# A change to a kernel

A Trainium2 kernel in raw Bass. Each change is traced through the code before it is run; then its result is given, and at the end why.

## The inputs

The reference program's inputs, by name, type and shape:

~~~text
dense_ctx: float32 [512, 16]
ids: int32 [512, 32]
tbl_0: float32 [125000, 32]
tbl_1: float32 [1250, 32]
tbl_2: float32 [12500, 32]
tbl_3: float32 [12500, 32]
tbl_4: float32 [12500, 32]
tbl_5: float32 [12500, 32]
tbl_6: float32 [1250, 32]
tbl_7: float32 [1250, 32]
tbl_8: float32 [125000, 32]
tbl_9: float32 [1000, 32]
tbl_10: float32 [1250, 32]
tbl_11: float32 [1250, 32]
tbl_12: float32 [1000, 32]
tbl_13: float32 [125000, 32]
tbl_14: float32 [125000, 32]
tbl_15: float32 [125000, 32]
tbl_16: float32 [1250, 32]
tbl_17: float32 [1250, 32]
tbl_18: float32 [125000, 32]
tbl_19: float32 [125000, 32]
tbl_20: float32 [1250, 32]
tbl_21: float32 [12500, 32]
tbl_22: float32 [1000, 32]
tbl_23: float32 [12500, 32]
tbl_24: float32 [12500, 32]
tbl_25: float32 [1250, 32]
tbl_26: float32 [1000, 32]
tbl_27: float32 [1000, 32]
tbl_28: float32 [1000, 32]
tbl_29: float32 [1250, 32]
tbl_30: float32 [1000, 32]
tbl_31: float32 [1000, 32]
W_top1: float32 [272, 512]
b_top1: float32 [512]
W_top2: float32 [512, 256]
b_top2: float32 [256]
W_top3: float32 [256, 1]
L0_rec_filter_0: float32 [1, 1024, 128]
L0_rec_filter_1: float32 [1, 4096, 128]
~~~

## The kernel

This version passes the check below.

~~~python
from contextlib import ExitStack
import concourse.bass as bass
from concourse import mybir
FP32 = mybir.dt.float32
FP32R = mybir.dt.float32r
INT32 = mybir.dt.int32
ALU = mybir.AluOpType
ACT = mybir.ActivationFunctionType
B, F, D = 512, 32, 32
N1 = N2 = 128
DENSE, H1, H2 = 16, 512, 256
P = 128
BLOCKS = B // P
DC = 4
COLS = DC * P
CPB = D // DC
CHUNKS = BLOCKS * CPB
HG = COLS // N2
GROUPS = F // HG
EACH = GROUPS // 2
SLOTS = DC * GROUPS
SHIFTS = F // 2
COPIES = P // F
UNROLL = 2
CPAIRS = DC // 2
TREE = 3
TOTALS = 4
DVE_PAIR = {0: 1, 4: 0, 8: 2, 12: 3, 16: 4}
PAIR_ORDER = list(DVE_PAIR.values())
PE_PRODUCT = {8: 1, 14: 2, 18: 3, 20: 0, 22: 4}
PRODUCT_ORDER = list(PE_PRODUCT.values())
ACT_HIGH16, DVE_LOW16 = 9, 12
ACT_HIGH, DVE_LOW, DVE_SUM = 25, 28, 0
ACT_X0 = 17
ACT_TURN, PE_TURN, ACT_TURNED = 4, 8, 13
DVE_Z1_HALF, DVE_Z1, DVE_Z2, PE_Z2, ACT_Z2 = 8, 12, 16, 22, 25
STEPS = 5
def dlrm_tower(nc, ids, tables, w0_ab, w0_ba, w0_half, w1, w_top1, b_top1, w_top2, b_top2, w_top3, dense_t,
               identity, parity, x0_dram, out):
    ctx = ExitStack()
    with ctx:
        def sb(name, shape, dt=FP32):
            return ctx.enter_context(nc.sbuf_tensor(name, shape, dt))
        def sem(name):
            return ctx.enter_context(nc.semaphore(name))
        ident = sb("ident", [P, P])
        ids_sb = sb("ids_sb", [P, BLOCKS, F], INT32)
        ids_next = sb("ids_next", [P, F], INT32)
        rows_next = sb("rows_next", [P, F, D])
        rows = sb("rows", [P, BLOCKS, F, D])
        x0 = [sb(f"x0_{i}", [P, F, DC]) for i in range(2)]
        turn_in = sb("turn_in", [P, DC * F])
        turned = sb("turned", [P, P])
        x4 = [sb(f"x4_{i}", [P, COLS]) for i in range(2)]
        shifts = [sb(f"shifts_{i}", [P, STEPS, COLS]) for i in range(2)]
        pair = [sb(f"pair_{i}", [P, COLS]) for i in range(3)]
        pair16 = sb("pair16", [P, COLS])
        pair16_hl = sb("pair16_hl", [P, COLS], FP32R)
        w0_sb = sb("w0_sb", [P, STEPS - 1, N1])
        w0_t = sb("w0_t", [P, STEPS - 1, N1])
        w0_half_sb = sb("w0_half_sb", [P, N1])
        w0_half_r = sb("w0_half_r", [P, N1], FP32R)
        w0_half_hl = sb("w0_half_hl", [P, N1], FP32R)
        parity_sb = sb("parity_sb", [P, 2])
        w1_sb = sb("w1_sb", [P, F, N2])
        w1_high = sb("w1_high", [P, F * N2], FP32R)
        w1_low = sb("w1_low", [P, F * N2], FP32R)
        cur_high = [sb(f"cur_high_{i}", [P, COLS], FP32R) for i in range(2)]
        cur_low = [sb(f"cur_low_{i}", [P, COLS], FP32R) for i in range(2)]
        sum1 = sb("sum1", [P, BLOCKS, DC, P])
        acc = sb("acc", [P, 4, 2, N2])
        parts = [[sb(f"parts_{i}{j}", [P, EACH * HG * N2]) for j in range(2)] for i in range(2)]
        half = sb("half", [P, 1024 + 512])
        left = [sb(f"left_{i}", [P, 2, 2, N2]) for i in range(TOTALS)]
        total = sb("total", [P, 2, N2])
        sum2 = sb("sum2", [P, BLOCKS, 2, N2])
        z2_rows = sb("z2_rows", [P, BLOCKS, N2])
        wt1 = sb("wt1", [P, 2, H1])
        wt1_dense = sb("wt1_dense", [DENSE, H1])
        wt2 = sb("wt2", [P, H1 // P, H2])
        wt3 = sb("wt3", [P, H2 // P])
        bt1 = sb("bt1", [P, H1 // P])
        bt2 = sb("bt2", [P, H2 // P])
        dense_sb = sb("dense_sb", [DENSE, B])
        z1 = sb("z1", [P, B])
        z1_half = sb("z1_half", [P, BLOCKS, 2, P])
        z2 = sb("z2", [P, B])
        free = w1_sb[:].rearrange("p h n -> p (h n)")
        a1 = free[:, 0:H1 // P * B].rearrange("p (k b) -> p k b", b=B)
        a2 = free[:, H1 // P * B:(H1 + H2) // P * B].rearrange("p (k b) -> p k b", b=B)
        y_sb = sb("y_sb", [1, B])
        bank = [ctx.enter_context(nc.psum_tensor(f"bank{i}", [P, COLS], FP32)) for i in range(8)]
        dve_bank, act_bank, cur_bank, turn_bank = bank[0:4], bank[4:6], bank[6], bank[7]
        a1_bank, a2_bank, y_bank = [cur_bank, act_bank[0], act_bank[1], dve_bank[0]], dve_bank[1:3], dve_bank[3]
        ids_in = sem("ids_in")
        w1_in = sem("w1_in")
        w0_in = sem("w0_in")
        top_in = sem("top_in")
        zeroed = sem("zeroed")
        w1_high_done = sem("w1_high_done")
        w1_low_done = sem("w1_low_done")
        w0_done = sem("w0_done")
        w0_half_high = sem("w0_half_high")
        gathered = sem("gathered")
        ids_moved = sem("ids_moved")
        rows_ready = sem("rows_ready")
        x0_ready = sem("x0_ready")
        turn_ready = sem("turn_ready")
        transposed = sem("transposed")
        turned_ready = sem("turned_ready")
        written = sem("written")
        loaded = sem("loaded")
        paired = sem("paired")
        high16 = sem("high16")
        low16 = sem("low16")
        multiplied = sem("multiplied")
        cur_high_ready = sem("cur_high_ready")
        cur_low_ready = sem("cur_low_ready")
        summed = sem("summed")
        for_dve = sem("for_dve")
        for_act = sem("for_act")
        mac = sem("mac")
        act_prod = sem("act_prod")
        tree = sem("tree")
        left_free = sem("left_free")
        folded = sem("folded")
        last_tree = sem("last_tree")
        z1_step = sem("z1_step")
        z2_step = sem("z2_step")
        z2_turned = sem("z2_turned")
        z2_ready = sem("z2_ready")
        top_product = sem("top_product")
        top_relu = sem("top_relu")
        y_ready = sem("y_ready")
        y_out = sem("y_out")
        block = ctx.enter_context(nc.Block())
        MACS = HG * EACH
        PAIRS = CHUNKS * CPAIRS
        WRITES, LOADS = 2, 1 + STEPS
        def wait(eng, semaphore, value):
            if not isinstance(value, int) or value > 0:
                eng.wait_ge(semaphore, value)
        def block_of(chunk):
            if isinstance(chunk, int):
                return chunk // CPB
            return (chunk >> (CPB.bit_length() - 1)).with_bounds(min_val=0, max_val=BLOCKS - 1)
        def in_block(chunk):
            if isinstance(chunk, int):
                return chunk % CPB
            return (chunk & (CPB - 1)).with_bounds(min_val=0, max_val=CPB - 1)
        def products_before(chunk, step):
            return (chunk - 1) * STEPS + PRODUCT_ORDER.index(step) + 1
        def body_loop(eng, body):
            body(0, True, False)
            with eng.Fori(1, CHUNKS // UNROLL - 1) as turn:
                body(turn * UNROLL, False, False)
            body(CHUNKS - UNROLL, False, True)
        @block.sync
        def _(sp):
            sp.dma_start(ids_sb[:], ids.rearrange("(k p) f -> p k f", p=P)).then_inc(ids_in, 16)
            sp.dma_start(ident[:], identity).then_inc(w0_in, 16)
            sp.dma_start(w0_sb[:], w0_ab).then_inc(w0_in, 16)
            sp.dma_start(w0_t[:], w0_ba).then_inc(w0_in, 16)
            sp.dma_start(w0_half_sb[:], w0_half).then_inc(w0_in, 16)
            sp.dma_start(parity_sb[:], parity).then_inc(w0_in, 16)
            sp.dma_start(w1_sb[:], w1.rearrange("(h m) n -> m h n", h=F)).then_inc(w1_in, 16)
            sp.dma_start(wt1[:], w_top1[0:2 * P, :].rearrange("(k p) n -> p k n", p=P)).then_inc(top_in, 16)
            sp.dma_start(wt1_dense[:], w_top1[2 * P:, :]).then_inc(top_in, 16)
            sp.dma_start(wt2[:], w_top2.rearrange("(k p) n -> p k n", p=P)).then_inc(top_in, 16)
            sp.dma_start(wt3[:], w_top3).then_inc(top_in, 16)
            sp.dma_start(bt1[:], b_top1).then_inc(top_in, 16)
            sp.dma_start(bt2[:], b_top2).then_inc(top_in, 16)
            sp.dma_start(dense_sb[:], dense_t).then_inc(top_in, 16)
            def shift_through_dram(c, u):
                sp.wait_ge(turned_ready, c + 1)
                wait(sp, loaded, (c - 1) * (LOADS * 16))
                to = x0_dram[u]
                for first_field, fields in ((0, F), (F, SHIFTS)):
                    if first_field > 0:
                        wait(sp, paired, (c - 1) * STEPS)
                    sp.dma_start(to[first_field:first_field + fields, :].rearrange("f (d b) -> (f d) b", d=DC),
                                 turned[0:fields * DC, :]).then_inc(written, 16)
                sp.wait_ge(written, (c + 1) * (WRITES * 16))
                def load(dst, first_field, field_step):
                    src = bass.AP(to.tensor, to.offset + first_field * COLS,
                                  [[COLS, F], [field_step * COLS, COPIES], [1, COLS]])
                    sp.dma_start(dst, src).then_inc(loaded, 16)
                load(x4[u][:], 0, 0)
                load(shifts[u][:, 0, :], SHIFTS, 0)
                for step in range(1, STEPS):
                    load(shifts[u][:, step, :], (step - 1) * COPIES, 1)
            shift_through_dram(0, 0)
            shift_through_dram(1, 1)
            def body(first_chunk, first, last):
                for u in range(UNROLL):
                    if not last:
                        shift_through_dram(first_chunk + u + 2, u)
            body_loop(sp, body)
            sp.wait_ge(y_ready, 1)
            sp.dma_start(out.rearrange("b o -> o b"), y_sb[:]).then_inc(y_out, 16)
            sp.wait_ge(y_out, 16)
        @block.gpsimd
        def _(pool):
            pool.wait_ge(ids_in, 16)
            for f in range(F):
                nc.gpsimd.indirect_dma_start(
                    out=rows[:, 0, f, :], out_offset=None, in_=tables[f],
                    in_offset=bass.IndirectOffsetOnAxis(ids_sb[:, 0, f:f + 1], 0)).then_inc(gathered, 16)
            def sum_parts(pair_no, t):
                tile = pair_no * 2 + t % 2
                src, width, at = parts[t // 2 % 2][t % 2], EACH * HG * N2 // 2, 0
                if t % 2 == 0:
                    pool.wait_ge(act_prod, (pair_no + 1) * (2 * EACH))
                    pool.wait_ge(mac, (pair_no + 1) * (2 * MACS))
                for level in range(TREE):
                    if level > 0:
                        pool.wait_ge(tree, tile * TREE + level)
                    if level == TREE - 1:
                        dst = left[t // 2 % TOTALS][:, t % 2, :, :].rearrange("p l n -> p (l n)")
                        pool.wait_ge(left_free, pair_no + 1)
                    else:
                        dst = half[:, at:at + width]
                    nc.gpsimd.tensor_tensor(dst, src[:, 0:width], src[:, width:2 * width],
                                            ALU.add).then_inc(tree, 1)
                    src, at, width = dst, at + width, width // 2
            tiles = CPB * DC
            rows_at = tiles - 2 * DC - 3
            EARLY = F * (tiles - 1 - rows_at) // tiles
            late = {t: [] for t in range(tiles)}
            for f in range(EARLY, F):
                late[(f - EARLY) * (rows_at - 1) // (F - EARLY)].append(f)
            for f in range(EARLY):
                late[rows_at + 1 + f * (tiles - 1 - rows_at) // EARLY].append(f)
            def gather(f):
                nc.gpsimd.indirect_dma_start(
                    out=rows_next[:, f, :], out_offset=None, in_=tables[f],
                    in_offset=bass.IndirectOffsetOnAxis(ids_next[:, f:f + 1], 0)).then_inc(gathered, 16)
            def fetch_ids(k):
                nc.gpsimd.tensor_copy(ids_next[:], ids_sb[:, bass.ds(k, 1), :].rearrange(
                    "p o f -> p (o f)")).then_inc(ids_moved, 1)
                pool.wait_ge(ids_moved, k)
            def block_body(k, next_block, one_after):
                for t in range(tiles if next_block else tiles - 1):
                    sum_parts(k * (tiles // 2) + t // 2, t)
                    if next_block and t == rows_at:
                        pool.wait_ge(gathered, (k + 2) * (F * 16))
                        nc.gpsimd.tensor_copy(
                            rows[:, bass.ds(k + 1, 1), :, :].rearrange("p o f d -> p (o f d)"),
                            rows_next[:].rearrange("p f d -> p (f d)")).then_inc(rows_ready, 1)
                        if one_after:
                            fetch_ids(k + 2)
                            pool.wait_ge(rows_ready, k + 2)
                    if (next_block and t < rows_at) or (one_after and t > rows_at):
                        for f in late[t]:
                            gather(f)
            pool.wait_ge(gathered, F * 16)
            nc.gpsimd.memset(half[:, 0:1], 0.0).then_inc(rows_ready, 1)
            fetch_ids(1)
            for f in range(EARLY):
                gather(f)
            with pool.Fori(0, BLOCKS - 2) as k:
                block_body(k, True, True)
            block_body(BLOCKS - 2, True, False)
            block_body(BLOCKS - 1, False, False)
        def rows_of(c):
            return rows[:, bass.ds(block_of(c), 1), :, bass.ds(in_block(c) * DC, DC)].rearrange("p o f d -> p (o f) d")
        def act_x0_waits(act, c):
            wait(act, act_prod, (c - 1) * (2 * EACH * CPAIRS))
            wait(act, mac, (c - 1) * (2 * MACS * CPAIRS))
        def act_x0(act, c, u):
            nc.scalar.copy(x0[u][:], rows_of(c)).then_inc(x0_ready, 1)
        def act_turn_waits(act, c):
            act.wait_ge(rows_ready, block_of(c) + 1)
            wait(act, transposed, c)
        def act_turn(act, c):
            nc.scalar.copy(turn_in[:].rearrange("p (f d) -> p f d", d=DC), rows_of(c)).then_inc(turn_ready, 1)
        def act_turned(act, c):
            act.wait_ge(transposed, c + 1)
            wait(act, written, c * (WRITES * 16))
            nc.scalar.copy(turned[:], turn_bank[:, 0:P]).then_inc(turned_ready, 1)
        def act_high16(act, c):
            act.wait_ge(paired, c * STEPS + PAIR_ORDER.index(0) + 1)
            wait(act, multiplied, products_before(c, 0))
            nc.scalar.copy(pair16_hl[:], pair16[:]).then_inc(high16, 1)
        def act_high(act, c, u):
            act.wait_ge(multiplied, (c + 1) * STEPS)
            wait(act, for_dve, (c - 1) * (2 * EACH * CPAIRS))
            nc.scalar.activation(cur_high[u][:], cur_bank[:], ACT.Relu).then_inc(cur_high_ready, 1)
        @block.scalar
        def _(act):
            act.wait_ge(w0_in, 5 * 16)
            nc.scalar.copy(w0_half_r[:], w0_half_sb[:]).then_inc(w0_half_high, 1)
            act.wait_ge(w1_in, 16)
            nc.scalar.copy(w1_high[:], w1_sb[:].rearrange("m h n -> m (h n)")).then_inc(w1_high_done, 1)
            act_turn_waits(act, 0)
            act_turn(act, 0)
            act_turned(act, 0)
            act_turn_waits(act, 1)
            act_turn(act, 1)
            act_turned(act, 1)
            act_x0(act, 0, 0)
            act_high16(act, 0)
            act_high(act, 0, 0)
            def body(first_chunk, first, last):
                for u in range(UNROLL):
                    c = first_chunk + u
                    for q in range(CPAIRS):
                        pair_no = c * CPAIRS + q
                        if q == 0:
                            act.wait_ge(x0_ready, c + 1)
                        wait(act, tree, (pair_no - 2) * (2 * TREE) + TREE + 1)
                        for e in range(EACH):
                            for ab in range(2):
                                slot = q * 2 * GROUPS + 4 * e + ab
                                if slot == ACT_X0 and not (last and u == UNROLL - 1):
                                    act_x0_waits(act, c + 1)
                                if slot == ACT_TURN and not last:
                                    act_turn_waits(act, c + 2)
                                act.wait_ge(for_act, (pair_no * EACH + e) * 2 + ab + 1)
                                for i in range(HG):
                                    h, at = 2 * e * HG + i, (e * HG + i) * N2
                                    ins = nc.scalar.activation(
                                        parts[q][ab][:, at:at + N2], act_bank[ab][:, i * N2:(i + 1) * N2],
                                        ACT.Copy, scale=x0[u][:, h, 2 * q + ab:2 * q + ab + 1])
                                ins.then_inc(act_prod, 1)
                                if slot == ACT_X0 and not (last and u == UNROLL - 1):
                                    act_x0(act, c + 1, 1 - u)
                                if slot == ACT_HIGH16 and not (last and u == UNROLL - 1):
                                    act_high16(act, c + 1)
                                if slot == ACT_HIGH and not (last and u == UNROLL - 1):
                                    act_high(act, c + 1, 1 - u)
                                if slot == ACT_TURN and not last:
                                    act_turn(act, c + 2)
                                if slot == ACT_TURNED and not last:
                                    act_turned(act, c + 2)
                                if slot == ACT_Z2 and last and u == UNROLL - 1:
                                    act.wait_ge(z2_turned, 1)
                                    nc.scalar.copy(z2[:, 0:B - P], turn_bank[:, 0:B - P]).then_inc(z2_ready, 1)
            body_loop(act, body)
            act.wait_ge(z2_turned, 2)
            nc.scalar.copy(z2[:, B - P:], turn_bank[:, B - P:]).then_inc(z2_ready, 1)
            act.wait_ge(top_in, 7 * 16)
            for i in range(H1 // P):
                act.wait_ge(top_product, i + 1)
                nc.scalar.activation(a1[:, i, :], a1_bank[i][:], ACT.Relu,
                                     bias=bt1[:, i:i + 1]).then_inc(top_relu, 1)
            for i in range(H2 // P):
                act.wait_ge(top_product, H1 // P + i + 1)
                nc.scalar.activation(a2[:, i, :], a2_bank[i][:], ACT.Relu,
                                     bias=bt2[:, i:i + 1]).then_inc(top_relu, 1)
            act.wait_ge(top_product, H1 // P + H2 // P + 1)
            nc.scalar.copy(y_sb[:], y_bank[0:1, :]).then_inc(y_ready, 1)
        def dve_pair(dve, c, u, step):
            dve.wait_ge(loaded, (c + 1) * (LOADS * 16))
            if step == 0:
                wait(dve, low16, c)
                wait(dve, high16, c)
                dst = pair16
            else:
                before = products_before(c + 1, 1) if step == 4 else products_before(c, {1: 4}.get(step, step))
                wait(dve, multiplied, before)
                dst = pair[step % 3]
            nc.vector.tensor_tensor(dst[:], shifts[u][:, step, :], x4[u][:], ALU.mult).then_inc(paired, 1)
        def dve_low16(dve, c):
            dve.wait_ge(high16, c + 1)
            nc.vector.tensor_tensor(pair16_hl[P // 2:, :], pair16[P // 2:, :], pair16_hl[P // 2:, :].bitcast(FP32),
                                    ALU.subtract).then_inc(low16, 1)
        def dve_low(dve, c, u):
            dve.wait_ge(cur_high_ready, c + 1)
            wait(dve, for_dve, (c - 1) * (2 * EACH * CPAIRS))
            nc.vector.scalar_tensor_tensor(
                out=cur_low[u][:], in0=cur_bank[:], scalar=0.0, in1=cur_high[u][:].bitcast(FP32),
                op0=ALU.max, op1=ALU.subtract).then_inc(cur_low_ready, 1)
        def dve_sum(dve, c):
            s1 = sum1[:, bass.ds(block_of(c), 1), :, :].rearrange("p o d b -> p (o d b)")
            wait(dve, summed, c)
            nc.vector.scalar_tensor_tensor(
                out=s1, in0=cur_bank[:], scalar=0.0, in1=s1, op0=ALU.max, op1=ALU.add).then_inc(summed, 1)
        def dve_z2(dve, first_block, end_block):
            dve.wait_ge(folded, end_block * (PAIRS // BLOCKS))
            n = slice(first_block, end_block)
            nc.vector.tensor_tensor(z2_rows[:, n, :], sum2[:, n, 0, :], sum2[:, n, 1, :], ALU.add).then_inc(z2_step, 1)
        def dve_fold(dve, pair_no, q4, k, tree_steps=None):
            dve.wait_ge(tree, (pair_no + 1) * (2 * TREE) if tree_steps is None else tree_steps)
            wait(dve, folded, pair_no)
            nc.vector.tensor_tensor(total[:], left[q4][:, :, 0, :], left[q4][:, :, 1, :],
                                    ALU.add).then_inc(left_free, 1)
            dve.wait_ge(left_free, pair_no + TOTALS + 1)
            s2 = sum2[:, bass.ds(k, 1), :, :].rearrange("p o t n -> p (o t n)")
            nc.vector.scalar_tensor_tensor(
                out=s2, in0=total[:].rearrange("p t n -> p (t n)"), scalar=0.0, in1=s2, op0=ALU.max,
                op1=ALU.add).then_inc(folded, 1)
        @block.vector
        def _(dve):
            nc.vector.memset(sum1[:], 0.0).then_inc(zeroed, 1)
            nc.vector.memset(sum2[:], 0.0).then_inc(zeroed, 1)
            nc.vector.memset(total[:], 0.0).then_inc(left_free, TOTALS)
            dve.wait_ge(w0_in, 5 * 16)
            nc.vector.tensor_tensor(w0_sb[:], w0_sb[:], w0_t[:], ALU.add).then_inc(w0_done, 1)
            dve.wait_ge(w0_half_high, 1)
            dve.wait_ge(w0_done, 1)
            nc.vector.tensor_scalar(w0_t[:, 0, :], w0_half_sb[:], parity_sb[:, 0:1], None, ALU.mult).then_inc(w0_done, 1)
            dve.wait_ge(w0_done, 2)
            nc.vector.scalar_tensor_tensor(
                out=w0_half_hl[:], in0=w0_half_r[:].bitcast(FP32), scalar=parity_sb[:, 1:2], in1=w0_t[:, 0, :],
                op0=ALU.mult, op1=ALU.add).then_inc(w0_done, 1)
            dve.wait_ge(w1_high_done, 1)
            nc.vector.tensor_tensor(w1_low[:], w1_sb[:].rearrange("m h n -> m (h n)"), w1_high[:].bitcast(FP32),
                                    ALU.subtract).then_inc(w1_low_done, 1)
            dve.wait_ge(zeroed, 2)
            for step in PAIR_ORDER:
                dve_pair(dve, 0, 0, step)
                if step == PAIR_ORDER[3]:
                    dve_low16(dve, 0)
            dve_low(dve, 0, 0)
            def body(first_chunk, first, last):
                for u in range(UNROLL):
                    c = first_chunk + u
                    for q in range(CPAIRS):
                        pair_no = c * CPAIRS + q
                        for e in range(EACH):
                            slot = q * 2 * GROUPS + 4 * e
                            if slot == DVE_SUM:
                                dve_sum(dve, c)
                            if e == (3, 1)[q] and not (first and u == 0):
                                dve_fold(dve, pair_no - CPAIRS, (u - 1) * CPAIRS % 4 + q, block_of(c - 1))
                            if not (last and u == UNROLL - 1):
                                if slot == DVE_LOW16:
                                    dve_low16(dve, c + 1)
                                if slot in DVE_PAIR:
                                    dve_pair(dve, c + 1, 1 - u, DVE_PAIR[slot])
                                if slot == DVE_LOW:
                                    dve_low(dve, c + 1, 1 - u)
                            elif slot == DVE_Z1_HALF:
                                dve.wait_ge(summed, CHUNKS)
                                nc.vector.tensor_tensor(z1_half[:], sum1[:, :, 0:2, :], sum1[:, :, 2:4, :],
                                                        ALU.add).then_inc(z1_step, 1)
                            elif slot == DVE_Z1:
                                dve.wait_ge(z1_step, 1)
                                nc.vector.tensor_tensor(z1[:].rearrange("p (k b) -> p k b", k=BLOCKS),
                                                        z1_half[:, :, 0, :], z1_half[:, :, 1, :],
                                                        ALU.add).then_inc(z1_step, 1)
                            elif slot == DVE_Z2:
                                dve_z2(dve, 0, BLOCKS - 1)
                            dve.wait_ge(for_dve, (pair_no * EACH + e + 1) * 2)
                            for n in range(e * HG, (e + 1) * HG):
                                for ab in range(2):
                                    i, h = n % HG, (2 * e + 1) * HG + n % HG
                                    before = dst = acc[:, u * CPAIRS + q, ab, :]
                                    if n == 0:
                                        before = parts[q][ab][:, 0:N2]
                                        dve.wait_ge(act_prod, pair_no * (2 * EACH) + ab + 1)
                                    else:
                                        dve.wait_ge(mac, pair_no * (2 * MACS) + 2 * n + ab - 1)
                                    if n == MACS - 1:
                                        dst = parts[q][ab][:, 0:N2]
                                    nc.vector.scalar_tensor_tensor(
                                        out=dst, in0=dve_bank[e % 2 * 2 + ab][:, i * N2:(i + 1) * N2],
                                        scalar=x0[u][:, h, 2 * q + ab:2 * q + ab + 1], in1=before, op0=ALU.mult,
                                        op1=ALU.add).then_inc(mac, 1)
            body_loop(dve, body)
            dve.wait_ge(act_prod, PAIRS * (2 * EACH))
            src, width = parts[CPAIRS - 1][1], EACH * HG * N2 // 2
            for level in range(TREE):
                if level == 0:
                    dve.wait_ge(mac, PAIRS * (2 * MACS))
                else:
                    dve.wait_ge(last_tree, level)
                dst = src[:, 0:width]
                if level == TREE - 1:
                    dst = left[(PAIRS - 1) % TOTALS][:, 1, :, :].rearrange("p l n -> p (l n)")
                nc.vector.tensor_tensor(dst, src[:, 0:width], src[:, width:2 * width], ALU.add).then_inc(last_tree, 1)
                width //= 2
                if level == 0:
                    dve_fold(dve, PAIRS - 2, (PAIRS - 2) % TOTALS, BLOCKS - 1)
            dve.wait_ge(last_tree, TREE)
            dve_fold(dve, PAIRS - 1, (PAIRS - 1) % TOTALS, BLOCKS - 1, tree_steps=PAIRS * (2 * TREE) - TREE)
            dve_z2(dve, BLOCKS - 1, BLOCKS)
        def pe_turn(pe, c):
            pe.wait_ge(turn_ready, c + 1)
            wait(pe, turned_ready, c)
            nc.tensor.transpose(turn_bank[:, 0:P], turn_in[:], ident[:]).then_inc(transposed, 1)
        def pe_product(pe, c, step):
            if step == PRODUCT_ORDER[0]:
                wait(pe, summed, c)
            if step == 0:
                pe.wait_ge(low16, c + 1)
                ins = nc.tensor.matmul(cur_bank[:], w0_half_hl[:], pair16_hl[:], start=False, stop=False)
            else:
                pe.wait_ge(paired, c * STEPS + PAIR_ORDER.index(step) + 1)
                ins = nc.tensor.matmul(cur_bank[:], w0_sb[:, step - 1, :], pair[step % 3][:],
                                       start=step == PRODUCT_ORDER[0], stop=step == PRODUCT_ORDER[-1])
            ins.then_inc(multiplied, 1)
        def pe_z2(pe, first_block, end_block):
            pe.wait_ge(z2_step, 1 if first_block == 0 else 2)
            for k in range(first_block, end_block):
                last = nc.tensor.transpose(turn_bank[:, k * P:(k + 1) * P], z2_rows[:, k, :], ident[:])
            last.then_inc(z2_turned, 1)
        @block.tensor
        def _(pe):
            pe.wait_ge(w0_in, 5 * 16)
            pe_turn(pe, 0)
            pe_turn(pe, 1)
            pe.wait_ge(w0_done, 3)
            for step in PRODUCT_ORDER:
                pe_product(pe, 0, step)
            pe.wait_ge(w1_low_done, 1)
            def body(first_chunk, first, last):
                for u in range(UNROLL):
                    c = first_chunk + u
                    for q in range(CPAIRS):
                        pair_no = c * CPAIRS + q
                        for g in range(GROUPS):
                            e = g // 2
                            for ab in range(2):
                                if g % 2 == 0:
                                    dst, ready = act_bank[ab], for_act
                                    wait(pe, act_prod, (pair_no * EACH + e - 1) * 2 + ab + 1)
                                else:
                                    dst, ready = dve_bank[e % 2 * 2 + ab], for_dve
                                    wait(pe, mac, (pair_no * EACH + e - 1) * (2 * HG))
                                t = 2 * q + ab
                                cols, fields = slice(t * P, (t + 1) * P), slice(g * COLS, (g + 1) * COLS)
                                slot = q * 2 * GROUPS + 2 * g + ab
                                if slot == 0:
                                    pe.wait_ge(cur_high_ready, c + 1)
                                nc.tensor.matmul(dst[:], cur_high[u][:, cols], w1_high[:, fields],
                                                 start=True, stop=False)
                                nc.tensor.matmul(dst[:], cur_high[u][:, cols], w1_low[:, fields],
                                                 start=False, stop=False)
                                if slot == 0:
                                    pe.wait_ge(cur_low_ready, c + 1)
                                nc.tensor.matmul(dst[:], cur_low[u][:, cols], w1_high[:, fields],
                                                 start=False, stop=True).then_inc(ready, 1)
                                if slot in PE_PRODUCT and not (last and u == UNROLL - 1):
                                    pe_product(pe, c + 1, PE_PRODUCT[slot])
                                if slot == PE_TURN and not last:
                                    pe_turn(pe, c + 2)
                                if slot == PE_Z2 and last and u == UNROLL - 1:
                                    pe_z2(pe, 0, BLOCKS - 1)
            body_loop(pe, body)
            pe.wait_ge(top_in, 7 * 16)
            pe.wait_ge(z1_step, 2)
            pe.wait_ge(act_prod, PAIRS * (2 * EACH))
            for i in range(H1 // P):
                n = slice(i * P, (i + 1) * P)
                if i == H1 // P - 1:
                    pe.wait_ge(mac, PAIRS * (2 * MACS) - 2 * HG)
                nc.tensor.matmul(a1_bank[i][:], wt1[:, 0, n], z1[:], start=True, stop=False)
                nc.tensor.matmul(a1_bank[i][:], wt1_dense[:, n], dense_sb[:], start=False, stop=False)
            pe_z2(pe, BLOCKS - 1, BLOCKS)
            pe.wait_ge(z2_ready, 2)
            for i in range(H1 // P):
                n = slice(i * P, (i + 1) * P)
                nc.tensor.matmul(a1_bank[i][:], wt1[:, 1, n], z2[:], start=False, stop=True).then_inc(top_product, 1)
            for i in range(H2 // P):
                for k in range(H1 // P):
                    if i == 0:
                        pe.wait_ge(top_relu, k + 1)
                    ins = nc.tensor.matmul(a2_bank[i][:], wt2[:, k, i * P:(i + 1) * P], a1[:, k, :],
                                           start=k == 0, stop=k == H1 // P - 1)
                ins.then_inc(top_product, 1)
            for k in range(H2 // P):
                pe.wait_ge(top_relu, H1 // P + k + 1)
                ins = nc.tensor.matmul(y_bank[0:1, :], wt3[:, k:k + 1], a2[:, k, :], start=k == 0,
                                       stop=k == H2 // P - 1)
            ins.then_inc(top_product, 1)
def kernel(**inputs):
    import numpy as np
    import concourse.bacc as bacc
    from concourse.bass_utils import run_bass_kernel_spmd
    f0 = np.asarray(inputs["L0_rec_filter_0"]).reshape(F, F, N1)
    h, shift = np.arange(F)[:, None], np.arange(SHIFTS)[None, :]
    partner = (h + shift) % F
    def by_step(w):
        w = w.reshape(F, STEPS - 1, COPIES, N1).transpose(0, 2, 1, 3)
        return np.ascontiguousarray(w.reshape(P, STEPS - 1, N1))
    back = f0[partner, h]
    back[:, 0] = 0
    low_h = np.arange(F) % SHIFTS
    both = np.stack([f0[low_h, low_h + SHIFTS]] * 2 + [f0[low_h + SHIFTS, low_h]] * 2, axis=1)
    odd = np.arange(P) % 2
    arrays = {
        "ids_dram": np.ascontiguousarray(inputs["ids"]),
        "w0_ab_dram": by_step(f0[h, partner]),
        "w0_ba_dram": by_step(back),
        "w0_half_dram": np.ascontiguousarray(both.reshape(P, N1)),
        "parity_dram": np.stack([odd, 1 - 2 * odd], axis=1).astype(np.float32),
        "w1_dram": np.asarray(inputs["L0_rec_filter_1"]).reshape(F * N1, N2),
        "w_top1_dram": np.asarray(inputs["W_top1"]),
        "b_top1_dram": np.ascontiguousarray(np.asarray(inputs["b_top1"]).reshape(H1 // P, P).T),
        "w_top2_dram": np.asarray(inputs["W_top2"]),
        "b_top2_dram": np.ascontiguousarray(np.asarray(inputs["b_top2"]).reshape(H2 // P, P).T),
        "w_top3_dram": np.ascontiguousarray(np.asarray(inputs["W_top3"]).reshape(H2 // P, P).T),
        "dense_dram": np.ascontiguousarray(np.asarray(inputs["dense_ctx"]).T),
        "identity_dram": np.eye(P, dtype=np.float32),
    }
    for f in range(F):
        arrays[f"table_{f}_dram"] = np.asarray(inputs[f"tbl_{f}"])
    nc = bacc.Bacc("TRN2", target_bir_lowering=False, num_devices=1)
    ap = {n: nc.dram_tensor(n, a.shape, mybir.dt.from_np(a.dtype), kind="ExternalInput").ap()
          for n, a in arrays.items()}
    out = nc.dram_tensor("y_dram", (B, 1), FP32, kind="ExternalOutput").ap()
    x0_dram = nc.dram_tensor("x0_scratch", (2, F + SHIFTS, COLS), FP32, kind="Internal").ap()
    dlrm_tower(nc, ap["ids_dram"], [ap[f"table_{f}_dram"] for f in range(F)], ap["w0_ab_dram"], ap["w0_ba_dram"],
               ap["w0_half_dram"], ap["w1_dram"], ap["w_top1_dram"], ap["b_top1_dram"], ap["w_top2_dram"],
               ap["b_top2_dram"], ap["w_top3_dram"], ap["dense_dram"], ap["identity_dram"], ap["parity_dram"],
               x0_dram, out)
    r = run_bass_kernel_spmd(nc, [arrays], core_ids=[0])
    return r.results[0]["y_dram"]
~~~

## The check

Each version is built for the chip and then run in the instruction-level simulator with its race detector on. The run must end, and the outputs must be finite and agree with the reference within bounds. A version can fail by a data race, a semaphore race, a deadlock, NaN or inf, wrong values, a read of memory that it has not written, or a refusal by the build. The simulator fills memory that was never written with NaN and refuses most reads of bytes that still belong to an earlier tile. The race detector takes semaphore waits and drains, with what follows from them, as order. Queue order serves between TensorE's matmuls and transposes, except in the row-tile case below; on another engine it does not order a compute instruction's write after an earlier compute instruction's read, whatever the distance. It also counts as data races, when nothing orders them, two engines on one PSUM bank and 32-partition quadrant, reads included; two matmuls from different row tiles of one tiling mode into one bank and quadrant; and two Pool instructions in which different Q7 cores both read or both write the same 16 partitions, the cores being counted from each operand's start partition. A wait on an engine's compute instruction covers its earlier compute instructions. Most reads of SBUF or PSUM bytes last written under another tensor's name are refused, padding included.

## Change 1, to the kernel above

~~~diff
--- before.py
+++ after.py
@@ -35,8 +35,9 @@
 ACT_TURN, PE_TURN, ACT_TURNED = 4, 8, 13
 DVE_Z1_HALF, DVE_Z1, DVE_Z2, PE_Z2, ACT_Z2 = 8, 12, 16, 22, 25
 STEPS = 5
+WARM_UP = 16
 def dlrm_tower(nc, ids, tables, w0_ab, w0_ba, w0_half, w1, w_top1, b_top1, w_top2, b_top2, w_top3, dense_t,
-               identity, parity, x0_dram, out):
+               identity, parity, select, x0_dram, out):
     ctx = ExitStack()
     with ctx:
         def sb(name, shape, dt=FP32):
@@ -89,11 +90,16 @@
         a1 = free[:, 0:H1 // P * B].rearrange("p (k b) -> p k b", b=B)
         a2 = free[:, H1 // P * B:(H1 + H2) // P * B].rearrange("p (k b) -> p k b", b=B)
         y_sb = sb("y_sb", [1, B])
+        select_in = parts[0][0][0:F, 0:(1 + STEPS) * P]
+        select_sb = [t[0:F, 0:(1 + STEPS) // 2 * P] for t in (cur_high[0], cur_low[0])]
+        fields_high, fields_low = cur_high[1][0:F, :], cur_low[1][0:F, :]
         bank = [ctx.enter_context(nc.psum_tensor(f"bank{i}", [P, COLS], FP32)) for i in range(8)]
         dve_bank, act_bank, cur_bank, turn_bank = bank[0:4], bank[4:6], bank[6], bank[7]
+        fields_bank, select_bank = act_bank[0], [act_bank[1]] + dve_bank + [act_bank[0]]
         a1_bank, a2_bank, y_bank = [cur_bank, act_bank[0], act_bank[1], dve_bank[0]], dve_bank[1:3], dve_bank[3]
         ids_in = sem("ids_in")
         w1_in = sem("w1_in")
+        select_read = sem("select_read")
         w0_in = sem("w0_in")
         top_in = sem("top_in")
         zeroed = sem("zeroed")
@@ -101,6 +107,11 @@
         w1_low_done = sem("w1_low_done")
         w0_done = sem("w0_done")
         w0_half_high = sem("w0_half_high")
+        select_ready = sem("select_ready")
+        fields_turned = sem("fields_turned")
+        fields_split = sem("fields_split")
+        selected = sem("selected")
+        x4_copied = sem("x4_copied")
         gathered = sem("gathered")
         ids_moved = sem("ids_moved")
         rows_ready = sem("rows_ready")
@@ -158,6 +169,7 @@
         @block.sync
         def _(sp):
             sp.dma_start(ids_sb[:], ids.rearrange("(k p) f -> p k f", p=P)).then_inc(ids_in, 16)
+            sp.dma_start(select_in, select).then_inc(select_read, 16)
             sp.dma_start(ident[:], identity).then_inc(w0_in, 16)
             sp.dma_start(w0_sb[:], w0_ab).then_inc(w0_in, 16)
             sp.dma_start(w0_t[:], w0_ba).then_inc(w0_in, 16)
@@ -172,15 +184,15 @@
             sp.dma_start(bt2[:], b_top2).then_inc(top_in, 16)
             sp.dma_start(dense_sb[:], dense_t).then_inc(top_in, 16)
             def shift_through_dram(c, u):
-                sp.wait_ge(turned_ready, c + 1)
-                wait(sp, loaded, (c - 1) * (LOADS * 16))
+                sp.wait_ge(turned_ready, c)
+                wait(sp, loaded, (c - 2) * (LOADS * 16))
                 to = x0_dram[u]
                 for first_field, fields in ((0, F), (F, SHIFTS)):
                     if first_field > 0:
                         wait(sp, paired, (c - 1) * STEPS)
                     sp.dma_start(to[first_field:first_field + fields, :].rearrange("f (d b) -> (f d) b", d=DC),
                                  turned[0:fields * DC, :]).then_inc(written, 16)
-                sp.wait_ge(written, (c + 1) * (WRITES * 16))
+                sp.wait_ge(written, c * (WRITES * 16))
                 def load(dst, first_field, field_step):
                     src = bass.AP(to.tensor, to.offset + first_field * COLS,
                                   [[COLS, F], [field_step * COLS, COPIES], [1, COLS]])
@@ -189,7 +201,6 @@
                 load(shifts[u][:, 0, :], SHIFTS, 0)
                 for step in range(1, STEPS):
                     load(shifts[u][:, step, :], (step - 1) * COPIES, 1)
-            shift_through_dram(0, 0)
             shift_through_dram(1, 1)
             def body(first_chunk, first, last):
                 for u in range(UNROLL):
@@ -271,12 +282,12 @@
             nc.scalar.copy(x0[u][:], rows_of(c)).then_inc(x0_ready, 1)
         def act_turn_waits(act, c):
             act.wait_ge(rows_ready, block_of(c) + 1)
-            wait(act, transposed, c)
+            wait(act, transposed, c - 1)
         def act_turn(act, c):
             nc.scalar.copy(turn_in[:].rearrange("p (f d) -> p f d", d=DC), rows_of(c)).then_inc(turn_ready, 1)
         def act_turned(act, c):
-            act.wait_ge(transposed, c + 1)
-            wait(act, written, c * (WRITES * 16))
+            act.wait_ge(transposed, c)
+            wait(act, written, (c - 1) * (WRITES * 16))
             nc.scalar.copy(turned[:], turn_bank[:, 0:P]).then_inc(turned_ready, 1)
         def act_high16(act, c):
             act.wait_ge(paired, c * STEPS + PAIR_ORDER.index(0) + 1)
@@ -288,16 +299,21 @@
             nc.scalar.activation(cur_high[u][:], cur_bank[:], ACT.Relu).then_inc(cur_high_ready, 1)
         @block.scalar
         def _(act):
+            act.wait_ge(select_read, 16)
+            for i, dst in enumerate(select_sb):
+                width = (1 + STEPS) // 2 * P
+                nc.scalar.copy(dst, select_in[:, i * width:(i + 1) * width]).then_inc(select_ready, 1)
             act.wait_ge(w0_in, 5 * 16)
             nc.scalar.copy(w0_half_r[:], w0_half_sb[:]).then_inc(w0_half_high, 1)
             act.wait_ge(w1_in, 16)
             nc.scalar.copy(w1_high[:], w1_sb[:].rearrange("m h n -> m (h n)")).then_inc(w1_high_done, 1)
-            act_turn_waits(act, 0)
-            act_turn(act, 0)
-            act_turned(act, 0)
             act_turn_waits(act, 1)
             act_turn(act, 1)
+            act.wait_ge(fields_turned, 1)
+            nc.scalar.copy(fields_high, fields_bank[0:F, :]).then_inc(fields_split, 1)
             act_turned(act, 1)
+            act.wait_ge(selected, 1)
+            nc.scalar.copy(x4[0][:], select_bank[0][:]).then_inc(x4_copied, 1)
             act_x0(act, 0, 0)
             act_high16(act, 0)
             act_high(act, 0, 0)
@@ -351,7 +367,14 @@
             act.wait_ge(top_product, H1 // P + H2 // P + 1)
             nc.scalar.copy(y_sb[:], y_bank[0:1, :]).then_inc(y_ready, 1)
         def dve_pair(dve, c, u, step):
-            dve.wait_ge(loaded, (c + 1) * (LOADS * 16))
+            shifted = shifts[u][:, step, :]
+            if isinstance(c, int) and c == 0:
+                i = PAIR_ORDER.index(step) + 1
+                dve.wait_ge(selected, 1 + i)
+                dve.wait_ge(x4_copied, 1)
+                shifted = select_bank[i][:]
+            else:
+                dve.wait_ge(loaded, c * (LOADS * 16))
             if step == 0:
                 wait(dve, low16, c)
                 wait(dve, high16, c)
@@ -360,7 +383,7 @@
                 before = products_before(c + 1, 1) if step == 4 else products_before(c, {1: 4}.get(step, step))
                 wait(dve, multiplied, before)
                 dst = pair[step % 3]
-            nc.vector.tensor_tensor(dst[:], shifts[u][:, step, :], x4[u][:], ALU.mult).then_inc(paired, 1)
+            nc.vector.tensor_tensor(dst[:], shifted, x4[u][:], ALU.mult).then_inc(paired, 1)
         def dve_low16(dve, c):
             dve.wait_ge(high16, c + 1)
             nc.vector.tensor_tensor(pair16_hl[P // 2:, :], pair16[P // 2:, :], pair16_hl[P // 2:, :].bitcast(FP32),
@@ -408,6 +431,9 @@
             nc.vector.tensor_tensor(w1_low[:], w1_sb[:].rearrange("m h n -> m (h n)"), w1_high[:].bitcast(FP32),
                                     ALU.subtract).then_inc(w1_low_done, 1)
             dve.wait_ge(zeroed, 2)
+            dve.wait_ge(fields_split, 1)
+            nc.vector.tensor_tensor(fields_low, fields_bank[0:F, :], fields_high.bitcast(FP32),
+                                    ALU.subtract).then_inc(fields_split, 1)
             for step in PAIR_ORDER:
                 dve_pair(dve, 0, 0, step)
                 if step == PAIR_ORDER[3]:
@@ -477,8 +503,8 @@
             dve_fold(dve, PAIRS - 1, (PAIRS - 1) % TOTALS, BLOCKS - 1, tree_steps=PAIRS * (2 * TREE) - TREE)
             dve_z2(dve, BLOCKS - 1, BLOCKS)
         def pe_turn(pe, c):
-            pe.wait_ge(turn_ready, c + 1)
-            wait(pe, turned_ready, c)
+            pe.wait_ge(turn_ready, c)
+            wait(pe, turned_ready, c - 1)
             nc.tensor.transpose(turn_bank[:, 0:P], turn_in[:], ident[:]).then_inc(transposed, 1)
         def pe_product(pe, c, step):
             if step == PRODUCT_ORDER[0]:
@@ -499,12 +525,25 @@
         @block.tensor
         def _(pe):
             pe.wait_ge(w0_in, 5 * 16)
-            pe_turn(pe, 0)
+            pe.wait_ge(w0_done, 3)
+            pe.wait_ge(w1_low_done, 1)
+            pe.wait_ge(gathered, (F - 6) * 16)
+            for _ in range(WARM_UP):
+                nc.tensor.matmul(cur_bank[:], w1_high[:, 0:P], w1_high[:, 0:COLS], start=True, stop=True)
+            pe.wait_ge(rows_ready, 1)
+            for d in range(DC):
+                ins = nc.tensor.transpose(fields_bank[0:F, d * P:(d + 1) * P], rows[:, 0, :, d], ident[:])
+            ins.then_inc(fields_turned, 1)
             pe_turn(pe, 1)
-            pe.wait_ge(w0_done, 3)
+            pe.wait_ge(select_ready, 2)
+            pe.wait_ge(fields_split, 2)
+            for i, step in enumerate([-1] + PAIR_ORDER):
+                at = (1 + step) % 3 * P
+                pick = select_sb[(1 + step) // 3][:, at:at + P]
+                nc.tensor.matmul(select_bank[i][:], pick, fields_high, start=True, stop=False)
+                nc.tensor.matmul(select_bank[i][:], pick, fields_low, start=False, stop=True).then_inc(selected, 1)
             for step in PRODUCT_ORDER:
                 pe_product(pe, 0, step)
-            pe.wait_ge(w1_low_done, 1)
             def body(first_chunk, first, last):
                 for u in range(UNROLL):
                     c = first_chunk + u
@@ -580,11 +619,15 @@
     low_h = np.arange(F) % SHIFTS
     both = np.stack([f0[low_h, low_h + SHIFTS]] * 2 + [f0[low_h + SHIFTS, low_h]] * 2, axis=1)
     odd = np.arange(P) % 2
+    copy = np.arange(COPIES)[None, :]
+    picked = [h + 0 * copy, h + SHIFTS + 0 * copy] + [h + step * COPIES + copy for step in range(STEPS - 1)]
+    select = np.arange(F)[:, None] == np.concatenate([p.ravel() % F for p in picked])[None, :]
     arrays = {
         "ids_dram": np.ascontiguousarray(inputs["ids"]),
         "w0_ab_dram": by_step(f0[h, partner]),
         "w0_ba_dram": by_step(back),
         "w0_half_dram": np.ascontiguousarray(both.reshape(P, N1)),
+        "select_dram": select.astype(np.float32),
         "parity_dram": np.stack([odd, 1 - 2 * odd], axis=1).astype(np.float32),
         "w1_dram": np.asarray(inputs["L0_rec_filter_1"]).reshape(F * N1, N2),
         "w_top1_dram": np.asarray(inputs["W_top1"]),
@@ -605,6 +648,6 @@
     dlrm_tower(nc, ap["ids_dram"], [ap[f"table_{f}_dram"] for f in range(F)], ap["w0_ab_dram"], ap["w0_ba_dram"],
                ap["w0_half_dram"], ap["w1_dram"], ap["w_top1_dram"], ap["b_top1_dram"], ap["w_top2_dram"],
                ap["b_top2_dram"], ap["w_top3_dram"], ap["dense_dram"], ap["identity_dram"], ap["parity_dram"],
-               x0_dram, out)
+               ap["select_dram"], x0_dram, out)
     r = run_bass_kernel_spmd(nc, [arrays], core_ids=[0])
     return r.results[0]["y_dram"]
~~~

### Trace

1. Hunks in order.
- Constant `WARM_UP = 16`; new argument `select`.
- Views `select_in` (in `parts[0][0]`, [32, 768]), `select_sb` (two [32, 384] views of `cur_high[0]`, `cur_low[0]`), `fields_high`, `fields_low` (rows 0:32 of `cur_high[1]`, `cur_low[1]`).
- `fields_bank` = bank 4; `select_bank` = banks 5, 0, 1, 2, 3, 4.
- Six new semaphores.
- SP: a DMA into `select_in`; waits on `turned_ready`, `loaded`, `written` drop by one chunk; `shift_through_dram(0, 0)` removed.
- ACT: `transposed`, `written` waits drop by one; two select copies, `fields_high` copy, `x4[0]` copy added; turn of chunk 0 removed.
- DVE: `dve_pair` reads `select_bank[i]` for chunk 0; `loaded` drops by one; `fields_low` added.
- PE: `pe_turn` waits drop by one; warm-up into bank 6, four transposes into bank 4, twelve select matmuls; `w0_done`, `w1_low_done` waits moved up; new wait on `gathered`.
- Host: `select` matrix.

2. Renumbered counters. Chunk 0 no longer increments `turn_ready`, `transposed`, `turned_ready`, `written`, `loaded`, so chunk c brings them to c, c, c, 32c, 96c. Chunk 1: `pe_turn` waits `turn_ready` 1, `act_turned` waits `transposed` 1 and `written` 0 (skipped), SP waits `turned_ready` 1, `written` 32. Chunk 2: ACT waits `transposed` 1 before rewriting `turn_in`; `act_turned` waits `written` 32; PE waits `turned_ready` 1; SP's `loaded` wait is 0, and `x0_dram[0]` has no earlier user. Chunk 3: `loaded` 96 = chunk 1's loads, the last readers of `x0_dram[1]`. Chunk 31: `loaded` 29·96, `written` 992, DVE waits 31·96. Every count is reachable and names the same event as before.

3. Can chunk 3's `loaded` 96 be filled by chunk 2's loads? SP waits `turned_ready` 3 first; that follows `act_turn(3)` in chunk 1, after `for_act` of chunk 1, after `cur_high_ready` 2, after products and `dve_pair(1)`, which waited 96. For that DVE wait: chunk 2's loads come after `wait(sp, paired, (c - 1) * STEPS)` = 5, which is only chunk 0's pairs. Chunk 2 also waits `turned_ready` 2, from ACT slot 13 of chunk 0, which waited `for_act` 8. That matmul stands after PE slot 8's `pe_product(pe, 1, 1)`, which waits `paired` 6, produced by `dve_pair(1, step 1)` after its `loaded` 96 wait. Chunk 2's loads therefore start only once 96 was reached.

4. `x4[0]` is now written by ACT. DVE reads it after `dve.wait_ge(x4_copied, 1)`. Chunk 2's load overwrites it after `paired` 5, the five chunk-0 reads. Closed by those two waits.

5. The new line `pe.wait_ge(gathered, (F - 6) * 16)` = 416. Who increments `gathered`? Pool issues 32 indirect DMAs in `for f in range(F)`, each `.then_inc(gathered, 16)`, with no wait between them, and only then `pool.wait_ge(gathered, F * 16)` = 512. The Trainium skill, "DMA: Bandwidth & Descriptors", states that on the GpSimd path each of the 16 engines posts its own +1, that an intermediate value does not tell which bytes landed, and that with several DMAs on one semaphore a later DMA's early completions can fill the count. So 416 can be met by gathers 0 to 25, by any other 26 of the 32, or by parts of all of them. No wait orders gathers 26 to 31 after the first 26. In the kernel before the change the waits on `gathered` are 512 and `(k + 2) * (F * 16)` = 1024, 1536, 2048. With `rows_at` = 21 and `EARLY` = 10, ten early and 22 late gathers are issued before each, and the next batch only after it. Each of those waits is the full total issued, unlike 416. Likewise `w0_in` waits 80 of five DMAs and `top_in` 112 of seven.

6. Does data depend on the 416 wait? The warm-up matmuls read only `w1_high`, covered by `w1_low_done` (DVE waited `w1_high_done` before it). The reads of `rows[:, 0, :, d]` follow `pe.wait_ge(rows_ready, 1)`, incremented by the memset after the 512 wait. No data race results from it. The wait remains one that different increments can meet, which the check lists as a semaphore race, and it is reached in the PE prologue on every run.

7. Bank 4 in the prologue. PE transposes: input [128, 32] stride 32, output [32, 128], four column ranges. ACT reads after `fields_turned` 1 and increments `fields_split` to 1; DVE reads after `fields_split` 1 and increments to 2; PE writes `select_bank[5]` after `fields_split` 2. The increments are in a fixed order, since DVE's depends on ACT's. DVE's subtract has one PSUM input.

8. Select banks into the main loop. Bank 5: ACT reads it after `selected` 1; DVE step i reads `select_bank[i]` after `selected` 1+i; the banks differ. PE's body slot 0 writes bank 4 with the `act_prod` wait negative and skipped, but `pe.wait_ge(cur_high_ready, c + 1)` precedes the matmul, and the last prologue product (step 4) waited `paired` 5, covering all five DVE reads. `act_high(0)` stands after the `x4[0]` copy on ACT, so `cur_high_ready` 1 covers bank 5.

9. Borrowed SBUF. `act_high(0)` overwrites `cur_high[0]` after `multiplied` 5, which covers the earlier select matmuls on PE and, through `select_ready` 2, ACT's own copies. `dve_low(0)` waits `cur_high_ready` 1. `cur_high[1]` and `cur_low[1]` are rewritten after `multiplied` 10. ACT's first write to `parts[0][0]` waits `for_act` 1, which follows `select_ready` 2, so the reads of `select_in` are complete. All are slices of the same tensors, so names match. `act_x0(act, 0, 0)` reads `rows` after `act_turn_waits(act, 1)` waited `rows_ready` 1.

10. Values. For step −1: `at` 0, `select_sb[0]`, block `h`, giving `x4`. Step 0: `at` 128, block h+16. Step 1: `at` 256, block h+copy. Steps 2, 3, 4: `select_sb[1]` at 0, 128, 256, blocks h+4+copy, h+8+copy, h+12+copy. These match the loads `(step - 1) * COPIES` with field step 1, partition h·4+copy, modulo 32. Columns are (d b), as in the DRAM scratch. FP32R operands are written by engine copies, high plus low rebuilds the value. Bank 6's first product has `start=True`, discarding the warm-up.

11. Progress. ACT: turn 1, `fields_high`, `turned` 1, `x4`. PE: `fields_turned`, `pe_turn(1)`, selects. Each wait is produced earlier without a cycle; `w1_low_done` needs only `w1_high_done`.

12. Weighing. Counts, banks, aliases and values close. The one fault is the wait for 416 on `gathered` while 32 unordered DMAs raise it to 512; it is present on every schedule and early. No data rests on it, which leaves some chance that the detector lets it through. Forecast: a semaphore race at that line.

Verdict before the run: it fails with a semaphore race (chance of passing: 22 in 100).

### Result

The version failed with a semaphore race.

~~~text
SemaphoreRace: PE (I-3855) waits for semaphore $115 gathered >= 416, which can be met by Pool (I-159) (incremented it to 16), Pool (I-162) (incremented it to 32), Pool (I-165) (incremented it to 48), Pool (I-168) (incremented it to 64), Pool (I-171) (incremented it to 80), Pool (I-174) (incremented it to 96), Pool (I-177) (incremented it to 112), Pool (I-180) (incremented it to 128), Pool (I-183) (incremented it to 144), Pool (I-186) (incremented it to 160), Pool (I-189) (incremented it to 176), Pool (I-192) (incremented it to 192), Pool (I-195) (incremented it to 208), Pool (I-198) (incremented it to 224), Pool (I-201) (incremented it to 240), Pool (I-204) (incremented it to 256), Pool (I-207) (incremented it to 272), Pool (I-210) (incremented it to 288), Pool (I-213) (incremented it to 304), Pool (I-216) (incremented it to 320), Pool (I-219) (incremented it to 336), Pool (I-222) (incre
~~~

## Trying a fix

Steps 5 and 12 found this: PE I-3855 is the 416 wait on `gathered`, and Pool I-159 onward are the first block's gathers. The message is cut after the increment to 336. The repair can give the first 26 gathers a count of their own, keeping the warm-up before the last six.

~~~diff
--- before.py
+++ after.py
@@ -37,4 +37,5 @@
 STEPS = 5
 WARM_UP = 16
+LAST_GATHERS = 6
 def dlrm_tower(nc, ids, tables, w0_ab, w0_ba, w0_half, w1, w_top1, b_top1, w_top2, b_top2, w_top3, dense_t,
                identity, parity, select, x0_dram, out):
@@ -113,4 +114,5 @@
         selected = sem("selected")
         x4_copied = sem("x4_copied")
+        first_gathered = sem("first_gathered")
         gathered = sem("gathered")
         ids_moved = sem("ids_moved")
@@ -217,5 +219,6 @@
                 nc.gpsimd.indirect_dma_start(
                     out=rows[:, 0, f, :], out_offset=None, in_=tables[f],
-                    in_offset=bass.IndirectOffsetOnAxis(ids_sb[:, 0, f:f + 1], 0)).then_inc(gathered, 16)
+                    in_offset=bass.IndirectOffsetOnAxis(ids_sb[:, 0, f:f + 1], 0)).then_inc(
+                        first_gathered if f < F - LAST_GATHERS else gathered, 16)
             def sum_parts(pair_no, t):
                 tile = pair_no * 2 + t % 2
@@ -255,5 +258,5 @@
                     sum_parts(k * (tiles // 2) + t // 2, t)
                     if next_block and t == rows_at:
-                        pool.wait_ge(gathered, (k + 2) * (F * 16))
+                        pool.wait_ge(gathered, (k + 1) * (F * 16) + LAST_GATHERS * 16)
                         nc.gpsimd.tensor_copy(
                             rows[:, bass.ds(k + 1, 1), :, :].rearrange("p o f d -> p (o f d)"),
@@ -265,5 +268,6 @@
                         for f in late[t]:
                             gather(f)
-            pool.wait_ge(gathered, F * 16)
+            pool.wait_ge(first_gathered, (F - LAST_GATHERS) * 16)
+            pool.wait_ge(gathered, LAST_GATHERS * 16)
             nc.gpsimd.memset(half[:, 0:1], 0.0).then_inc(rows_ready, 1)
             fetch_ids(1)
@@ -528,5 +532,5 @@
             pe.wait_ge(w0_done, 3)
             pe.wait_ge(w1_low_done, 1)
-            pe.wait_ge(gathered, (F - 6) * 16)
+            pe.wait_ge(first_gathered, (F - LAST_GATHERS) * 16)
             for _ in range(WARM_UP):
                 nc.tensor.matmul(cur_bank[:], w1_high[:, 0:P], w1_high[:, 0:COLS], start=True, stop=True)
~~~

`first_gathered` ends at 416, so every wait on it needs all 26 increments. `gathered` reaches 96, then 608, 1120 and 1632, each awaited by Pool before the next batch is issued. `rows_ready` still follows all 32 gathers. One semaphore is added. The remaining risk is a fault in the select prologue that the first message hid; steps 7 to 11 find its banks, aliases and counts ordered. Chance of passing: 87 in 100.

The patched version passed the check.

The run confirms that separate counts cure the fault; it was not run on a chip. `first_gathered` carries exactly the 26 gathers that PE awaits, and `gathered` carries the last six and the later batches. The split gives up no overlap: the warm-up still need not wait for the last six gathers. The price is one more semaphore. The waits for `w0_in` 80 and `top_in` 112 are also on several DMAs; they are full totals and need no mending. The six edits passed together, so none is proven alone.

## Why change 1 failed

The Trainium skill, "DMA: Bandwidth & Descriptors", gives the ground: only the full 16 of a DMA says that its data has landed, and with several DMAs in flight on one semaphore a later DMA's early completions can fill the count. Before the change, each wait on `gathered` was for all that had been issued, and the next batch came after it.

By the code only the checker objects: the warm-up reads `w1_high` alone, and the transposes of `rows` follow `pe.wait_ge(rows_ready, 1)`.

The trace in hindsight. Step 5 decided it, and its numbers recount. Step 11 is false in "`w1_low_done` needs only `w1_high_done`": in DVE's stream it also stands behind waits for `w0_in` 80, `w0_half_high` 1 and `w0_done` 1 and 2, none of which forms a cycle. Step 10's "FP32R operands are written by engine copies" does not hold for `fields_low`, which DVE's subtract writes; the verdict does not rest on it. The first result settles the doubt of step 12: the detector reports the wait although no data rests on it. The patched version passed, so no second fault stood behind it in this check.

To carry over. When a change adds a wait on a semaphore that several DMAs in flight increment, look at each increment that its value leaves out. Such an increment is safe if it is ordered after the wait, or after the increments that the wait counts. If it is ordered after neither, as with the last six gathers here, the wait is a semaphore race in this check even if it serves only for timing.
